# A change to a kernel

A Trainium2 kernel in raw Bass. Each change is traced through the code before it is run; then its result is given, and at the end why.

## The inputs

The reference program's inputs, by name, type and shape:

~~~text
x: float32 [3125, 256]
src: int32 [53125]
dst: int32 [53125]
edge_type_200: int32 [53125]
edge_weight: float32 [53125]
L0_gnn_Ws: float32 [4, 256, 64]
L0_gnn_bs: float32 [4, 64]
L0_gnn_aw: float32 [4, 129]
L0_gnn_ab: float32 [4]
L0_ffn_gate_w: float32 [256, 16]
L0_ffn_gate_b: float32 [16]
L0_ffn_w1: float32 [16, 256, 512]
L0_ffn_w2: float32 [16, 256, 512]
L0_ffn_w3: float32 [16, 512, 256]
L1_gnn_rel_emb: float32 [200, 256]
L1_gnn_weight_neighbor: float32 [256, 256]
L1_gnn_a: float32 [768, 1]
L1_gnn_W3: float32 [768, 768]
L1_gnn_loop_weight: float32 [256, 256]
L1_gnn_evolve_loop_weight: float32 [256, 256]
L1_ffn_attention_mask: float32 [8, 1, 1, 256]
L1_ffn_wr: float32 [256, 1]
L1_ffn_br: float32 [1]
L1_ffn_w1: float32 [256, 1024]
L1_ffn_b1: float32 [1024]
L1_ffn_w2: float32 [1024, 256]
L1_ffn_b2: float32 [256]
~~~

## The kernel

This version passes the check below. Parts that the changes do not touch are left out, as marked.

~~~python
# ... lines 1 to 6 stand in the diff
BF16 = mybir.dt.bfloat16
I32 = mybir.dt.int32
U32 = mybir.dt.uint32
I16 = mybir.dt.int16
ACT = mybir.ActivationFunctionType
AX = mybir.AxisListType
N, D, E, H, O = 3125, 256, 53125, 4, 64
NT = 200
P, NB = 125, 25
EC = E // P
EH = (E + 127) // 128 * 128
SL = 18
WIN = SL * 128
EP = E + WIN
NCH = NB * SL
# ... lines 22 to 25 left out
NX, HID = 16, 512
# ... lines 27 to 30 left out
FH = 1024
ST = (KSEL + 127) // 128
RH = 2 + 2 * D
RW = RH + D + 2
# ... lines 35 to 37 left out
class Lane:
    def __init__(self, sem):
        self.sem, self.count, self.ops, self.seen = sem, 0, [], {}
# ... lines 41 to 48 left out
    def sig(self, fn, *tickets):
        self.wait(*tickets)
        self.ops.append(lambda e: fn(e).then_inc(self.sem, 1))
        self.count += 1
        return self.sem, self.count
    def dma(self, slot, fn, *tickets):
        self.wait(*tickets)
        self.ops.append(lambda e: fn(e).then_inc(slot.sem, 16))
        slot.count += 16
        return slot.sem, slot.count
    @property
    def last(self):
        return self.sem, self.count
# ... lines 62 to 67 left out
    def guard(self, test, emit):
        at = self.count
        ops = self.collect(emit)
        self.ops.append(("if", test, ops, at, self.count - at))
    def run(self, e):
        def play(ops):
            for f in ops:
                if not isinstance(f, tuple):
                    f(e)
                elif f[0] == "if":
                    _, test, inner, at, signals = f
# ... lines 79 to 86 left out
                else:
                    _, turns, index, inner = f
# ... lines 89 to 102 left out
class Slot:
    def __init__(self, sem):
        self.sem, self.count = sem, 0
    @property
    def last(self):
        return self.sem, self.count
def gnn_ffn_kernel(nc, x, src, dst, etype, elem, Ws, bs, aw, ab, gate_w, gate_b, w1, w2, w3, rel, wn, a, W3,
                   loop_w, evolve_w, wr, br, fw1, fb1, fw2, fb2, out):
    ctx = ExitStack()
    with ctx:
        names = [0]
        def sb(scope, shape, dt, parts=None):
            names[0] += 1
            return scope.enter_context(nc.sbuf_tensor(f"t{names[0]}", list(shape), dt))
        def dram(name, shape, dt):
            return nc.dram_tensor(name, list(shape), dt).ap()
        def sem(name):
            return ctx.enter_context(nc.semaphore(name))
        PE, AC, DV, PO, SP = [Lane(sem(f"s_{n}")) for n in ("pe", "act", "dve", "pool", "sp")]
# ... lines 122 to 128 left out
        def weave(*gens):
            gens = list(gens)
            while gens:
                gens = [g for g in gens if next(g, gens) is not gens]
        def meet(*but):
            tickets = [q.last for q in lanes + [PX] + slots if q.count and q not in but]
            for q in lanes:
                q.wait(*tickets)
        class Slow:
            def __init__(self, name, start, turn):
# ... lines 139 to 143 left out
                first = Lane(sem(f"s_{name}_v")), Lane(sem(f"s_{name}_sp"))
                done = sem(f"s_{name}_done")
                ready = start(*first, own[0])
                def emit():
                    for q in self.qs:
                        q.ops.append(lambda e, q=q: (e.wait_ge(done, index[id(e)] + 1), e.sem_inc(q.spare, 1)))
                    turn(self.qs, own[1:], self.add, lambda e: index[id(e)])
                    self.qs[3].do(lambda e: e.sem_inc(done, 1), self.add.last)
                emit()
                for x in self.qs + own[1:] + [self.add]:
                    step[x.sem] = x.count
                for q, mine in zip(lanes, self.qs):
                    ops = [o for f, l in zip(first, (DV, SP)) if l is q for o in f.ops]
# ... lines 157 to 161 left out
        banks = [psum[:, i, :] for i in range(8)]
        def ts(q, out_, in_, s1, s2, op0, op1, *w, accum=None):
            kw = dict(accum_out=accum) if accum is not None else {}
            if op1 is None:
                return q.sig(lambda e: e.tensor_scalar(out_, in_, s1, None, op0, **kw), *w)
            return q.sig(lambda e: e.tensor_scalar(out_, in_, s1, s2, op0, op1, **kw), *w)
        def tt(q, out_, a_, b_, op, *w):
            return q.sig(lambda e: e.tensor_tensor(out_, a_, b_, op), *w)
        def stt(q, out_, a_, s, b_, op0, op1, *w, accum=None):
            kw = dict(accum_out=accum) if accum is not None else {}
            return q.sig(lambda e: e.scalar_tensor_tensor(out=out_, in0=a_, scalar=s, in1=b_, op0=op0, op1=op1, **kw), *w)
        def cp(q, out_, in_, *w):
            if q is AC:
                return q.sig(lambda e: e.activation(out_, in_, ACT.Copy), *w)
            return q.sig(lambda e: e.tensor_copy(out_, in_), *w)
        def act(out_, in_, func, *w, **kw):
            return AC.sig(lambda e: e.activation(out_, in_, func, **kw), *w)
# ... lines 179 to 184 left out
        def mm(out_, l, r, first, lastm, *w, sig=True, q=PE):
            fn = lambda e: e.matmul(out_, l, r, start=first, stop=lastm, skip_group_check=True)
            return q.sig(fn, *w) if sig else q.do(fn, *w)
# ... lines 188 to 199 left out
        class Ring:
            def __init__(self, tiles):
                self.tiles, self.used = tiles, []
            def dot(self, width, a_, s, b_, op0, op1, *w, accum):
                i, k = len(self.used), len(self.tiles)
                self.used.append(stt(DV, self.tiles[i % k][0:a_.shape[0], 0:width], a_, s, b_, op0, op1,
                                     *w, self.used[i - k] if i >= k else None, accum=accum))
                return self.used[-1]
        def floor_div(q, out_, in_, d, *w):
            t = ts(q, out_, in_, 0.5, 1.0 / d, ALU.add, ALU.mult, *w)
            t = ts(q, out_, out_, -0.5, MAGIC, ALU.add, ALU.add, t)
            return ts(q, out_, out_, MAGIC, None, ALU.subtract, None, t)
# ... lines 212 to 236 left out
        PO.sig(lambda e: e.affine_select(out=ident[:], in_=ident[:], compare_op=ALU.not_equal, fill=1.0, base=0,
                                         pattern=[[-1, 128]], channel_multiplier=1), t)
        PO.sig(lambda e: e.affine_select(out=tri_ge[:], in_=ones[:], compare_op=ALU.is_ge, fill=0.0, base=0,
                                         pattern=[[-1, 128]], channel_multiplier=1), t)
        PO.sig(lambda e: e.affine_select(out=tri_lt[:], in_=ones[:], compare_op=ALU.is_gt, fill=0.0, base=0,
                                         pattern=[[1, 128]], channel_multiplier=-1), t)
        PO.sig(lambda e: e.iota(iota_i[:], [[1, 128]], base=0, channel_multiplier=0))
        PO.sig(lambda e: e.iota(pidx_i[:], [[0, 1]], base=0, channel_multiplier=1))
        PO.sig(lambda e: e.iota(node_i[:], [[P, NB]], base=0, channel_multiplier=1))
        PO.sig(lambda e: e.iota(pat_i[:], [[P, NB]], base=0, channel_multiplier=0))
# ... lines 247 to 253 left out
        x_sb = sb(ctx, [P, NB, D], F32)
        src_c = sb(ctx, [128, NCH], F32)
        dst_c = sb(ctx, [128, NCH], F32)
        et_c = sb(ctx, [128, NCH], F32)
# ... lines 258 to 262 left out
        mv = sb(ctx, [P, NB, 2], F32)
        var = sb(ctx, [P, NB], F32)
        rstd = sb(ctx, [P, NB], F32)
        nscr = sb(ctx, [P, NB], F32)
        nbias = sb(ctx, [P, NB], F32)
        def rsqrt_steps(y, v, scr, *w):
# ... lines 269 to 272 left out
            for _ in range(3):
                t = tt(DV, scr, y, y, ALU.mult, t)
                yield t
                t = stt(DV, scr, scr, -0.5, v, ALU.mult, ALU.mult, t)
                yield t
                t = stt(DV, y, scr, 1.5, y, ALU.add, ALU.mult, t)
# ... lines 279 to 281 left out
        def stats(xs, mv, var, rstd, scr, bn, *w):
# ... lines 283 to 286 left out
            for i in range(k):
                DV.sig(lambda e, i=i: e.bn_aggr(mv[:, i, :], bn[:, i, :]), t)
            t = ts(DV, var, mv[:, :, 1], 1e-5, None, ALU.add, None, DV.last)
            return rsqrt(rstd, var, scr, t)
        wn_sb = sb(ctx, [128, 2, D], F32)
        rel_sb = sb(ctx, [100, 2, D], F32)
        fb1_sb = sb(ctx, [128, FH // 128], F32)
        fb2_b = sb(ctx, [128, D], F32)
        wr_b = sb(ctx, [128, D], F32)
        br_b = sb(ctx, [128, 1], F32)
        wsd = sb(ctx, [128, 3, D], F32)
        hrs = sb(ctx, [128, NCH], F32)
# ... lines 299 to 303 left out
        iota_h = sb(ctx, [128, 128], BF16)
# ... lines 305 to 308 left out
        el_c = sb(L0, [128, NCH], F32)
# ... lines 310 to 313 left out
        ce = sb(L0, [128, NCH, H], F32)
        hib = sb(L0, [128, NCH], F32)
        sdst = sb(L0, [128, NCH], F32)
# ... lines 317 to 340 left out
        def load_x(g):
            return load(SP, s_x[g], x_sb[:, 5 * g:5 * g + 5, :], x_v[:, 5 * g:5 * g + 5, :])
# ... lines 343 to 366 left out
        def scores_of_weights():
# ... lines 368 to 378 left out
            for h in range(H):
                for k in range(2):
                    mm(banks[4][:, 8 * k + 2 * h:8 * k + 2 * h + 2], wT[:, 2 * h + k, :], awT[:, 0:2, h], True, True, t, sig=False)
                t1 = mm(banks[4][0:1, 16 + 2 * h:18 + 2 * h], awT[:, 2, h:h + 1], awT[:, 0:2, h], True, True)
# ... lines 383 to 388 left out
            E_["bsa"] = mm(banks[6][:, 0:H], ones[0:1, :], bsa[:, 2, :], True, True, t)
# ... lines 390 to 404 left out
        sel = sb(L0a, [NB, NCH], F32)
# ... lines 406 to 412 left out
        vmask = sb(L0a, [128, NCH], F32)
# ... lines 414 to 421 left out
        PO.sig(lambda e: e.iota(b2304_i[:], [[0, 1]], base=0, channel_multiplier=WIN))
        PO.sig(lambda e: e.iota(woff_i[:], [[90 * 128, 5]], base=0, channel_multiplier=128))
        PO.sig(lambda e: e.iota(lim_i[:], [[P, NB]], base=P, channel_multiplier=0))
# ... lines 425 to 428 left out
        t = PO.sig(lambda e: e.affine_select(out=sel[:], in_=ones[0:NB, 0:1].broadcast_to([NB, NCH]),
                                             compare_op=ALU.is_ge, fill=0.0, base=0,
                                             pattern=[[1, NCH]], channel_multiplier=-SL), PO.last)
        t_wcon = PO.sig(lambda e: e.affine_select(out=sel[:], in_=sel[:], compare_op=ALU.is_ge, fill=0.0, base=SL - 1,
                                                  pattern=[[-1, NCH]], channel_multiplier=SL), t)
# ... lines 434 to 466 left out
        def edges():
            cp(DV, row16[:, 0, :], dst_i[:], t_dst)
            fill(DV, cnt[:], 0.0)
            used, first = [], DV.last
            for b in range(1, NB):
                used.append(ts(DV, junk[:, b % 4, :], row16[:, 0, :], float(P * b), 0.0, ALU.is_lt, ALU.add, first,
                               used[b - 5] if b >= 5 else None, accum=cnt[0:P, b:b + 1]))
# ... lines 474 to 486 left out
            t1 = mm(banks[7][0:NB, 0:1], cnt[0:P, 0:NB], ones[0:P, 0:1], True, True, t_cnt, t_const)
            t2 = mm(banks[7][:, 32:64], ones[0:P, :], cnt[0:P, :], True, True)
# ... lines 489 to 492 left out
            t = ts(DV, lo_t[:], lo_t[:], MAGIC, None, ALU.subtract, None, t)
            yield
            t3 = tt(DV, stc[:], banks[7][0:NB, 0:1], b2304[:], ALU.subtract, t1, t2, t_wcon)
            t6 = cp(DV, st_f[:], banks[7][:, 32:64], t2)
            for i in range(5):
                t4 = mm(banks[5][0:90, i:i + 1], sel[:, 90 * i:90 * i + 90], stc[:], True, True, t3, t_wcon)
# ... lines 499 to 507 left out
            t = stt(DV, row16[:, 2, :], lo_t[:], -float(P), rec[:, :, 0], ALU.mult, ALU.add, t, t_rc)
# ... lines 509 to 514 left out
            t8 = tt(DV, wide[0:1, 0:NB - 1], st_f[0:1, 1:NB], st_f[0:1, 0:NB - 1], ALU.subtract, t6)
# ... lines 516 to 523 left out
            t9 = stt(DV, more_i[:], more_f[:, 0, :], 0.0625, more_f[:, 1, :], ALU.mult, ALU.mult, t9)
# ... lines 525 to 530 left out
            t8 = mm(banks[7][:, 304:305], ones[0:1, :], wide[0:1, 27:28], True, True, t8, t3, t6)
# ... lines 532 to 542 left out
            while len(t_tr) < 10:
# ... lines 544 to 566 left out
            t = ts(DV, hib[:], hib[:], MAGIC, float(P), ALU.subtract, ALU.mult, t)
# ... lines 568 to 570 left out
            E_["sd"] = stt(DV, sdst[:], src_c[:], dump[:, 0:1], vmask[:], ALU.subtract, ALU.mult, t2, t_dump)
# ... lines 572 to 578 left out
        def norms(g, xn_g, *w):
# ... lines 580 to 599 left out
        def shift(b):
            t_xn.append(act(xn[:, b % 4, :], x_sb[:, b, :], ACT.Identity, t_nb[b // 5], t_tr[b - 4] if b >= 4 else None,
                            scale=rstd[:, b:b + 1], bias=nb0[:, b:b + 1]))
        def turn(b):
# ... lines 604 to 641 left out
        chain = edges()
        for _ in range(5):
# ... lines 644 to 729 left out
        S = sb(L0, [128, 8, FW], F32)
# ... lines 731 to 747 left out
        def near(b, k):
            p = b % 2
            w = slice(k * WIN // NEAR, (k + 1) * WIN // NEAR)
            T["near", b, k] = act(gap[:, k % 2, :], rows[:, p, 0, w], ACT.Abs, T["row", b, 0], t_nn, T.get("ohd'%d" % (k % 2)),
                                  bias=nnode[:, b:b + 1])
            T["ohd", b, k] = act(ohd[:, p, w], gap[:, k % 2, :], ACT.Relu, T["near", b, k], T.get(("G", SL * b - SL - 1)),
                                 bias=1.0, scale=-1.0)
# ... lines 755 to 767 left out
        def prep(q):
            b, j0, n = subs[q]
            p = b % 2
            def equal(j):
                c = j - b * SL
                T["eq", j] = stt(DV, eq[:, j % 20, :], rsrc[:, p, 128 * c:128 * c + 128], src_c[:, j:j + 1], tri_ge[:],
                                 ALU.is_equal, ALU.mult, T["row", b, 2], T.get(("S", j - 20)), t_const, tc, accum=ecnt[:, j:j + 1])
# ... lines 775 to 794 left out
        def table(q):
            b, j0, n = subs[q]
            for i in range(n):
                c = j0 + i - b * SL
                for k in range(3):
                    T["T", q] = mm(banks[7][:, 100 * i:100 * i + 100], ohl[:, b % 2, 128 * c:128 * c + 128],
                                   tab[:, k, :], k == 0, k == 2, T["ohl", b], t_tab, T.get(("tm", q - 1)),
                                   sig=(i == n - 1 and k == 2))
        def feats(j):
            b, c = j // SL, j % SL
            for k, f in enumerate((f_hi, f_lo)):
                T["G", j] = mm(banks[j % 4][:, 0:GW], ohd[:, b % 2, 128 * c:128 * c + 128], f[:, b, :], k == 0, k == 1,
                               T["ohd", b, (128 * c + 127) * NEAR // WIN], t_fl[-1], t_fh[-1], E_["ones"], T.get(("vals", j - 4)), sig=(k == 1))
        def score(j):
# ... lines 809 to 812 left out
            T["w", j] = T["w", j + 1] = act(zw[:, j // 2 % 3, 1], zw[:, j // 2 % 3, 0], ACT.Exp, T["z", j], T.get(("vals", j - 5)),
                                            scale=-0.05)
        def weigh(j):
            v = lambda ap: ap.rearrange("p (h o) -> p h o", h=H)
            T["vals", j] = stt(DV, v(vals[:, j % 3, :]), zw[:, j // 2 % 3, 1, j % 2, :].unsqueeze(2).broadcast_to([128, H, O + 1]), 1.0,
                               v(banks[j % 4][:, 0:FW]), ALU.min, ALU.mult, T["w", j], T["G", j], T.get(("S", j - 3)))
        def merge(j):
            T["S", j] = mm(banks[4 + j % 3][:, 0:FW], eq[:, j % 20, :], vals[:, j % 3, :], True, True, T["vals", j], T["eq", j],
                           T.get(("Sc", j - 3)))
        def add(j):
# ... lines 823 to 832 left out
            if j == NCH - 1:
                T["add", j] = landed(NB - 1, s_last0)
        load(SP, s_wl, fb2_b[:], fb2.rearrange("(o d) -> o d", o=1).broadcast_to([128, D]))
        load(SP, s_wl, wr_b[:], wr.rearrange("d o -> o d").broadcast_to([128, D]))
# ... lines 837 to 849 left out
        for j in range(NCH):
            q, i, n = chunk_sub[j]
            if j + 3 < NCH:
# ... lines 853 to 860 left out
            if j % 2 == 0 and j + 3 < NCH:
# ... lines 862 to 868 left out
        t_sums = [s.last for s in s_add] + [T["add", NCH - 1]]
        meet()
        L0.close()
        LB = ctx.enter_context(ExitStack())
        lw = sb(LB, [128, 2, 2 * D], F32)
# ... lines 874 to 900 left out
        oh = big(2, NX, NB)
# ... lines 902 to 927 left out
        t_rep, t_half, t_sum, t_nb1, t_xn, t_tr, t_xT, t_lm, t_lg, t_xl, t_oh = [[] for _ in range(11)]
        fill(PO, keep[:], 1.0)
        t_keep = fill(PO, keep[:, :, 0:1], 0.0, PO.last)
        PO.sig(lambda e: e.iota(dest_i[:], [[0, 2], [P, NB]], base=1, channel_multiplier=1))
        PO.sig(lambda e: e.iota(spare_i[:], [[0, MT]], base=N + 1, channel_multiplier=1))
# ... lines 933 to 945 left out
        def sum_up(g):
# ... lines 947 to 959 left out
            xg = x_sb[:, 5 * g:5 * g + 5, :].rearrange("p k (h o) -> p k h o", h=H)
            t_sum.append(tt(DV, xg, xg, h4[:, :, :, 0:O], ALU.add, t))
        def moments1(g, t_in, t_out):
            s5 = slice(5 * g, 5 * g + 5)
            for i in range(5):
                t = DV.sig(lambda e, i=i: e.bn_stats(bn[:, i, :], x_sb[:, 5 * g + i, :]), t_in[g],
                           t_out[g - 1] if g else None)
                yield
            for i in range(5):
                DV.sig(lambda e, i=i: e.bn_aggr(mv[:, 5 * g + i, :], bn[:, i, :]), t)
                yield
            t = ts(DV, var[:, s5], mv[:, s5, 1], 1e-5, None, ALU.add, None, DV.last)
            yield
            for t in rsqrt_steps(rstd[:, s5], var[:, s5], nscr[:, s5], t):
                yield
            t_out.append(stt(DV, nbias[:, s5], mv[:, s5, 0], -1.0, rstd[:, s5], ALU.mult, ALU.mult, t))
        def norm1(g):
            p = g % 2
            for b in range(5 * g, 5 * g + 7):
                if b < 5 * g + 5:
                    t_xn.append(act(xn1[:, p, b - 5 * g, :], x_sb[:, b, :], ACT.Identity, t_nb1[g], t_tr[5 * g - 6] if g >= 2 else None,
                                    t_xl[g - 2] if g >= 2 else None, scale=rstd[:, b:b + 1], bias=nbias[:, b:b + 1]))
# ... lines 982 to 985 left out
            load(SP, s_x1, d_x2[625 * g:625 * g + 625].rearrange("(k p) d -> p k d", p=P), x_sb[:, 5 * g:5 * g + 5, :], t_sum[g])
# ... lines 987 to 994 left out
        def gate(b):
            g, i = b // 5, b % 5
            for k in range(2):
                t = mm(banks[3 + g % 3][0:P, NX * i:NX * i + NX], xT1[:, b % 3, k, :], gw[:, k, :], k == 0, k == 1, t_xT[b], t_gw,
                       t_lg[g - 3] if g >= 3 else None, sig=(k == 1))
            t_lm.append(t)
        def choose(g):
            for _ in range(6):
# ... lines 1003 to 1012 left out
            t = tt(DV, lg, lg, be(mx[:, s5]), ALU.subtract, t)
# ... lines 1014 to 1033 left out
            for k in range(2):
                t = tt(DV, oh[:, k, :, s5], ie, ef[:, k, s5].unsqueeze(1).broadcast_to([P, NX, 5]), ALU.is_equal, t2)
# ... lines 1036 to 1039 left out
            t_oh.append(tt(DV, both[:, :, s5], oh[:, 0, :, s5], oh[:, 1, :, s5], ALU.add, t))
# ... lines 1041 to 1058 left out
        load(SP, s_lw, lw[:, :, 0:D], loop_w.rearrange("(k p) d -> p k d", p=128))
        t_lw = load(SP, s_lw, lw[:, :, D:2 * D], evolve_w.rearrange("(k p) d -> p k d", p=128))
# ... lines 1061 to 1063 left out
        t1 = mm(banks[0][0:P, 0:NX], tri_lt[0:P, 0:P], tot[:], True, True, t_tot, t_xT[-1])
        t2 = mm(banks[1][:, 0:NX], ones[0:P, :], tot[:], True, True, t_xT[-1])
# ... lines 1066 to 1069 left out
        t = tt(DV, tbeg[:], tend[:], ntile[:], ALU.subtract, t)
        t = stt(DV, off[:], tbeg[0:P, :], 128.0, banks[0][0:P, 0:NX], ALU.mult, ALU.add, t, t1)
        t = stt(DV, both[:], incl[:], -1.0, off[:].unsqueeze(2).broadcast_to([P, NX, NB]), ALU.add, ALU.add, t)
        for k in range(2):
            t1 = tt(DV, oh[:, k], oh[:, k], both[:], ALU.mult, t)
            red(DV, pos[:, k, :], oh[:, k].rearrange("p e b -> p b e"), ALU.add, t1)
        t = floor_div(DV, tl[:], pos[:], 128, DV.last)
        t_ln = stt(DV, ln[:], tl[:], -128.0, pos[:], ALU.mult, ALU.add, t)
        bt = lambda ap: ap.unsqueeze(2).broadcast_to([P, NB, MT])
        t_ot = []
        for k in range(2):
            t = tt(DV, ot[:, k, :, 1, :], iota[0:P, 0:MT].unsqueeze(1).broadcast_to([P, NB, MT]), bt(tl[:, k, :]),
                   ALU.is_equal, t_ln)
            t1 = tt(DV, ot[:, k, :, 0, :], ot[:, k, :, 1, :], bt(dest[:, k, :]), ALU.mult, t, t_dest)
            t_ot.append((t1, tt(PO, ot[:, k, :, 1, :], ot[:, k, :, 1, :], bt(gg[:, k, :]), ALU.mult, t, t1)))
        def tile_table():
            t = tt(DV, cmp_[:], tend[0:1, :].unsqueeze(1).broadcast_to([1, MT, NX]),
                   iota[0:1, 0:MT].unsqueeze(2).broadcast_to([1, MT, NX]), ALU.is_le, t_tend)
            t2 = stt(DV, puts[:], iota[0:1, 0:4], -1.0, tend[0:1, NX - 1:NX].broadcast_to([1, 4]), ALU.mult, ALU.add, t_tend)
# ... lines 1089 to 1094 left out
            for out_, in_, d, w in ((te[:, 1, :], te[:, 0, :], WR, t), (puts[:], puts[:], 4, t2)):
# ... lines 1096 to 1099 left out
                t3 = ts(DV, out_, out_, MAGIC, None, ALU.subtract, None, w)
                yield
            t1 = stt(DV, te[:, 1, :], te[:, 1, :], -float(WR), te[:, 0, :], ALU.mult, ALU.add, t3)
# ... lines 1103 to 1111 left out
        def lists():
            for i in range(2 * NB):
# ... lines 1114 to 1116 left out
                if i % 4 == 3:
                    t = act(og[:], iota[0:P, :], ACT.Abs, w, AC.last, scale=-1.0, bias=ln[:, k, b:b + 1])
                    t = act(o, og[:], ACT.Relu, t, scale=-1.0, bias=1.0)
                else:
                    t = ts(DV, o, iota[0:P, :], ln[:, k, b:b + 1], None, ALU.is_equal, None, w)
                t_l.append(mm(banks[2][:, 0:2 * MT], o, ot[:, k, b].rearrange("p s t -> p (s t)"), i == 0, i == 2 * NB - 1, t,
# ... lines 1123 to 1128 left out
        t1 = ts(DV, lt[:, 0, :], lst[:, 0, :], -1.0, 0.0, ALU.add, ALU.max, t)
        t_gidx = cp(DV, gidx[:], lt[:, 0, :], t1)
        t2 = stt(DV, lt[:, 1, :], lst[:, 0, :], 0.5, spare[:], ALU.is_lt, ALU.mult, t, t_dest)
        t2 = stt(DV, lt[:, 1, :], lst[:, 0, :], -1.0, lt[:, 1, :], ALU.add, ALU.add, t2)
# ... lines 1133 to 1139 left out
        fb1_r = sb(M3, [FH // 128, 128], F32)
# ... lines 1141 to 1207 left out
        def weigh_y(t):
            U["ye", t] = act(ye[:, t % 4, :], banks[6 + t % 2][:, 0:D], ACT.Copy, U["Y", t], U.get(("put", t - 4)),
                             scale=gwt[:, t:t + 1])
# ... lines 1211 to 1213 left out
        def weights_1():
# ... lines 1215 to 1217 left out
            PO.sig(lambda e: e.iota(iota2_i[:], [[1, NT]], base=0, channel_multiplier=0))
            L_["iota2"] = cp(PO, iota2[:], iota2_i[:], PO.last)
            cp(PO, iota2_h[:], iota2_i[:])
            L_["iota_h"] = cp(PO, iota_h[:], iota_i[:])
# ... lines 1222 to 1228 left out
            for k in range(6):
                t = stt(DV, junk1[:, k % 2, :], W3_sb[:, k, :], 1.0, a_b[:], ALU.mult, ALU.mult, t_w3,
                        U.get("junk1"), accum=wcol[:, k:k + 1])
# ... lines 1232 to 1235 left out
            for k0, k1 in ((0, 4), (4, 6)):
                for k in range(k0, k1):
                    t1 = mm(bank[:, 128 * (k - k0):128 * (k - k0) + 128], wcol[:, k:k + 1].broadcast_to([128, 128]), ident[:],
# ... lines 1239 to 1241 left out
            t = tr(bank[:, 0:FH // 128], fb1_r[:], ident[0:FH // 128, 0:FH // 128], t_w3, U["bank0"], q=PX)
            L_["fb1"] = evac(fb1_sb[:], bank[:, 0:FH // 128], t)
            yield
            for i in range(2):
                t = stt(DV, junk1[0:100, i, 0:D], rel_sb[:, i, :], 1.0, wsd[0:100, 2, :], ALU.mult, ALU.mult, L_["wsd"], t_wr,
                        U["junk%d" % (1 - i)], accum=hrc[:, i:i + 1])
# ... lines 1248 to 1253 left out
            for i in range(2):
                t1 = mm(bank[:, 100 * i:100 * i + 100], hrc[:, i:i + 1].broadcast_to([100, 128]), ident[0:100, 0:100],
# ... lines 1256 to 1258 left out
            for i in range(2):
                for k in range(2):
                    t1 = mm(bank[0:100, D * i:D * i + D], relT[:, k, i, :], wn_sb[:, k, :], k == 0, k == 1, t_relT, t_wr,
# ... lines 1262 to 1267 left out
        for t in range(-2, MT + 1):
# ... lines 1269 to 1289 left out
            if t >= 0 and next(beside, beside) is beside:
                u, n = t - DOT0, MT0 - DOT0
                for j in range(NCH * u // n, min(NCH, NCH * (u + 1) // n)) if u >= 0 else ():
                    ring6.dot(NT, iota2[:], et_c[:, j:j + 1], hr_b[:], ALU.is_equal, ALU.mult, L_["hrb"], L_["iota2"],
                              accum=hrs[:, j:j + 1])
# ... lines 1295 to 1313 left out
        L1 = ctx.enter_context(ExitStack())
        loops = sb(L1, [P, NB, 2 * D], F32)
        hd = sb(L1, [P, NB], F32)
        dstl = sb(L1, [128, NCH], F32)
        L1a = ctx.enter_context(ExitStack())
        h2 = sb(L1a, [P, 2, 5, D], F32)
        rest = sb(L1a, [P, 2, 5, D], F32)
        row2 = sb(L1a, [P, 2, 5, RW // 2], F32)
        row2_h = row2[:].bitcast(BF16)
# ... lines 1323 to 1325 left out
        t_nb2, t_hn, t_hi, t_rest, t_sc, t_hst, t_ht, t_hT, t_lp, t_lo = [[] for _ in range(10)]
        t_x2 = [load(SP, s_x2[g], x_sb[:, 5 * g:5 * g + 5, :], d_x2[625 * g:625 * g + 625].rearrange("(k p) d -> p k d", p=P), t_put)
                for g in range(5)]
        t_one = fill(PO, row2_h[:, :, :, RW - 2:RW], 1.0)
        wsd_c = wcol[:, 0:4].rearrange("p (s k) -> p k s", k=2)
        t = tt(DV, dstl[:].rearrange("p (b c) -> p b c", c=SL), dst_c[:].rearrange("p (b c) -> p b c", c=SL),
               pat[:].unsqueeze(2).broadcast_to([128, NB, SL]), ALU.subtract)
        t_dstl = stt(DV, dstl[:], slow[:, 0:1].broadcast_to([128, NCH]), 65536.0, dstl[:], ALU.mult, ALU.add, t)
        def norm2(g):
            p = g % 2
            for b in range(5 * g, 5 * g + 7):
# ... lines 1337 to 1342 stand in the diff
                    loop_product(b - 2)
        def turn2(b):
            for k in range(2):
                t = tr(banks[b % 3][:, k * P:k * P + P], h2[:, (b // 5) % 2, b % 5, 128 * k:128 * k + 128], ident[0:P, 0:P],
                       t_hn[b], t_hT[b - 3] if b >= 3 else None, sig=(k == 1))
            t_ht.append(t)
            t_hT.append(cp(AC, hT[:, b % 3].rearrange("p k n -> p (k n)"), banks[b % 3][:, 0:2 * P], t,
                           t_lp[b - 3] if b >= 3 else None))
        def loop_product(b):
            g, i = b // 5, b % 5
            for k in range(2):
                mm(banks[6 + g % 2][0:P, 2 * i:2 * i + 2], hT[:, b % 3, k, :], wsd_c[:, k, :], k == 0, k == 1, t_hT[b],
                   t_sc[g - 2] if g >= 2 else None, sig=False)
            for k in range(2):
                t = mm(banks[3 + b % 3][0:P, :], hT[:, b % 3, k, :], lw[:, k, :], k == 0, k == 1, t_lw,
                       t_lo[b - 3] if b >= 3 else None, sig=(k == 1))
            t_lp.append(t)
            t_lo.append(cp(AC, loops[:, b, :], banks[3 + b % 3][0:P, :], t))
# ... lines 1361 to 1368 stand in the diff
            t = cp(DV, mid, rest[:, p], t, t_hst[g - 2] if g >= 2 else None)
            yield
            t = tt(DV, lo, rest[:, p], mid, ALU.subtract, t)
            yield
            sc2 = banks[6 + g % 2][0:P, 0:10].rearrange("p (b s) -> p b s", s=2)
# ... lines 1374 to 1380 stand in the diff
                norm2(g)
                weave(rows2(g))
        t_rows = [s.last for s in s_h]
        meet()
        L1a.close()
        wt = sb(L1, [P, NB], F32)
# ... lines 1387 to 1409 left out
        def turn1_(qs, own, add, index):
# ... lines 1411 to 1416 left out
            for h_, r_, w in ((h_src, r_src, t1), (h_dst, r_dst, t2)):
                lo, mid, hi = [r_[:].bitcast(BF16)[:, 2 + D * i:2 + D * i + D] for i in range(3)]
                t = tt(dv, h_[:], lo, mid, ALU.add, w)
                t = tt(dv, h_[:], h_[:], hi, ALU.add, t)
            stt(dv, jk1[:, 0, :], h_dst[:], 1.0, wsd[:, 1, :], ALU.mult, ALU.mult, t, accum=s1[:, 0:1])
            t = stt(dv, jk1[:, 1, :], r_row[:], 1.0, wsd[:, 2, :], ALU.mult, ALU.mult, t3, accum=s1[:, 1:2])
            t = tt(dv, s1[:, 0:1], s1[:, 0:1], s1[:, 1:2], ALU.add, t)
            t = tt(dv, s1[:, 0:1], s1[:, 0:1], r_src[:, 0:1], ALU.add, t, t1)
            t = stt(dv, s1[:, 0:1], s1[:, 0:1], 0.01, s1[:, 0:1], ALU.mult, ALU.max, t)
            t = ac.sig(lambda e: e.activation(s1[:, 1:2], s1[:, 0:1], ACT.Exp), t)
            t = dv.sig(lambda e: e.reciprocal(s1[:, 2:3], s1[:, 1:2]), t)
            t = tt(dv, val1[:, D:D + 1], s1[:, 1:2], s1[:, 2:3], ALU.mult, t)
            t1 = tt(dv, r_row[:], r_row[:], h_src[:], ALU.add, t, t3)
            t = ts(dv, val1[:, 0:D], r_row[:], val1[:, D:D + 1], None, ALU.mult, None, t, t1)
            put_sums(pe, ac, po, add, d_agg, same1, val1, sum1, ri1, t, t_eq, t_ri)
        Slow("b", start1, turn1_)
# ... lines 1433 to 1441 stand in the diff
        load(SP, s_wf, fw1_sb[:], fw1.rearrange("(k p) h -> p k h", p=128))
# ... lines 1443 to 1449 stand in the diff
        junk3 = sb(L1, [128, 4, P], BF16)
        ring3 = Ring([junk3[:, i, :] for i in range(4)])
        agg = sb(L1, [P, 2, SW], F32)
# ... lines 1453 to 1461 stand in the diff
        key_i = sb(L1, [P, 2, NB], I32)
        key1 = sb(L1, [P, 2, NB], F32)
        half = sb(L1, [P, NB], F32)
        bound = sb(L1, [128, 2, 1], F32)
        cand = sb(L1, [128, 31], F32)
        more1 = agg[:].rearrange("p i f -> p (i f)")[:, 0:32 * NB // 2].bitcast(BF16)[:, 0:31 * NB].rearrange("p (n b) -> p n b", b=NB)
        cnt1 = sb(L1, [P, 31], F32)
        passed = sb(L1, [128, 31], F32)
        digit = sb(L1, [128, 1], F32)
        flags = sb(L1, [P, 2, NB], F32)
        upto = sb(L1, [P, 2, NB], F32)
        taken = sb(L1, [P, NB], F32)
        s_msg = [slot(f"s_msg{i}") for i in range(RB)]
        s_out = slot("s_out")
        a_slow = sb(L1, [P, D + 1], F32)
        s_slow = sem("s_slow")
        s_last1 = Slot(sem("s_last1"))
        V = {}
# ... lines 1480 to 1482 left out
        SS, EX, AL, NA = range(4)
        def fetch_row(j):
            fn = lambda e: e.indirect_dma_start(msg[:, j % RB, 0:RW // 2], None, d_h,
                                                bass.IndirectOffsetOnAxis(ap=src_r[:, j:j + 1], axis=0))
            w = t_srci, t_gap, V.get(("sum", j - RB)), *t_rows
            if j % SL == SL - 1:
                more(j // SL, s_last1, fn, *w)
            else:
                V["row", j] = PO.dma(s_msg[j % RB], fn, *w)
            if j % SL == 2 and j > SL:
                V["row", j - 3] = landed(j // SL - 1, s_last1)
            if j == NCH - 1:
                V["row", j] = landed(NB - 1, s_last1)
        def hd_row(b):
            assert 3 not in held
            V["hdp", b] = mm(banks[3][:, 256:256 + P], hd[:, b:b + 1].broadcast_to([P, 128]), ident[0:P, 0:P],
# ... lines 1499 to 1501 left out
        def look(j):
            b = j // SL
            V["et", j] = ts(DV, msg_h[:, j % RB, RW:RW + NT], iota2_h[:], et_c[:, j:j + 1], None, ALU.is_equal, None,
                            V.get(("sum", j - RB)))
            V["look", j] = ring3.dot(P, iota[:, 0:P], dstl[:, j:j + 1], hd_b[:, b % 2, :], ALU.is_equal, ALU.mult, V["hdb", b],
                                     t_dstl, accum=hds[:, j:j + 1])
        def alphas(q):
            j0 = q * SUB
            js = slice(j0, j0 + SUB)
            v = lambda i: sc[:, q % NS, i, :]
            t = tt(DV, v(SS), hds[:, js], hrs[:, js], ALU.add, V["look", j0 + SUB - 1], V.get(("oh", j0 - (NS - 1) * SUB - 1)))
            yield
            s0 = j0 % RB
            t = tt(DV, v(SS), v(SS), msg[:, s0:s0 + SUB, 0], ALU.add, t,
                   *[V["row", j] for j in range(j0, j0 + SUB)])
            yield
            t = stt(DV, v(SS), v(SS), 0.01, v(SS), ALU.mult, ALU.max, t)
            V["ex", q] = act(v(EX), v(SS), ACT.Exp, t)
        def weights_of(q):
            v = lambda i: sc[:, q % NS, i, :]
            t = rcp(v(SS), v(EX), V["ex", q])
            yield
            t = tt(DV, v(AL), v(EX), v(SS), ALU.mult, t)
# ... lines 1525 to 1537 stand in the diff
            p = b % 2
            def get(b=b):
                SP.ops.append(lambda e: e.wait_ge(*V["agg", b]))
                SP.ops.append(lambda e: e.dma_start(a_slow[:], d_agg[P * b:P * b + P]).then_inc(s_slow, 16))
            def take(b=b):
                DV.ops.append(lambda e: e.wait_ge(s_slow, 16 * b + 16))
                DV.ops.append(lambda e: e.tensor_tensor(agg[:, p, 0:D], agg[:, p, 0:D], a_slow[:, 0:D], ALU.add))
# ... lines 1545 to 1548 left out
        def finish(b):
# ... lines 1550 to 1552 left out
            V["agg", b] = act(agg[:, p, :], banks[p][0:P, 0:SW], ACT.Copy, V["sum", b * SL + SL - 1], V.get(("vT", b - 2)),
                              V.get(("deg", b - 2)), scale=-1.0)
# ... lines 1555 to 1569 left out
            cp(AC, aggT[:, p].rearrange("p k n -> p (k n)"), banks[2][:, 0:2 * P], t, V.get(("mm", b - 2)))
# ... lines 1571 to 1578 left out
            for k in range(2):
                mm(banks[3][0:P, 0:D], aggT[:, p, k, :], wn_sb[:, k, :], k == 0, False, V["aggT", b], V.get("bank3"), sig=False)
            for k in range(2):
                t1 = mm(banks[3][0:P, 0:D], vT[:, p, k, :], relwn[:, k, :], False, k == 1, sig=(k == 1))
            V["mm", b] = t1
            xb = x_sb[:, b, :]
            t = stt(DV, xb, loops[:, b, 0:D], deg[:, p, 0:1], xb, ALU.mult, ALU.add, t)
            yield
            t = stt(DV, xb, loops[:, b, D:2 * D], deg[:, p, 1:2], xb, ALU.mult, ALU.add, t)
# ... lines 1588 to 1590 left out
            V["bank3"] = V["x3", b] = stt(DV, xb, banks[3][0:P, 0:D], 0.0, xb, ALU.max, ALU.add, t, V["mm", b])
            yield
        def norm3(i, b0, b1):
            p, n = i % 2, b1 - b0
            s = slice(b0, b1)
            t = V["x3", b1 - 1]
            for b in range(b0, b1):
                t1 = DV.sig(lambda e, b=b: e.bn_stats(bn[:, b - b0, :], x_sb[:, b, :]), t, V.get(("mv", i - 1)))
                yield
            for b in range(b0, b1):
                V["mv", i] = DV.sig(lambda e, b=b: e.bn_aggr(mv[:, b, :], bn[:, b - b0, :]), t1)
            t = ts(DV, var[:, s], mv[:, s, 1], 1e-5, None, ALU.add, None, V["mv", i])
# ... lines 1603 to 1621 stand in the diff
            p, n = i % 2, b1 - b0
            w = P * n
            for b in range(b0, b1):
                k0 = b - b0
                while 2 in held:
                    yield
                for k in range(2):
                    t = tr(banks[2][:, P * k:P * k + P], xn3[:, p, k0, 128 * k:128 * k + 128], ident[0:P, 0:P], V["xn3", b],
                           V.get("bank2"), sig=(k == 1))
                if b == b1 - 1:
                    V["turn", i] = t
                V["bank2"] = t = cp(AC, xT3[:, :, P * k0:P * k0 + P], banks[2][:, 0:2 * P].rearrange("p (k n) -> p k n", k=2), t,
                                    V.get(("up", i - 1)))
                yield
            m0 = 0
            per = 4 // n
            while m0 < FH // 128:
                ms = range(m0, min(m0 + 4 * per, FH // 128))
                for m in ms:
                    bank = 4 + (m - m0) // per
                    o = banks[bank][:, w * ((m - m0) % per):w * ((m - m0) % per) + w]
# ... lines 1643 to 1650 stand in the diff
                    bank = 4 + (m - m0) // per
                    o = banks[bank][:, w * ((m - m0) % per):w * ((m - m0) % per) + w]
                    t2 = act(gf[:, m, 0:w], o, ACT.Gelu_apprx_tanh, t1, V.get(("down", i - 1)), bias=fb1_sb[:, m:m + 1])
                for bank in range(4, 8):
                    V["bank%d" % bank] = t2
                yield
                m0 = ms[-1] + 1
            yield
            for b in range(b0, b1):
                k0 = b - b0
                bank = 4 + k0
                for m in range(FH // 128):
                    t = mm(banks[bank][0:P, 0:D], gf[:, m, P * k0:P * k0 + P], fw2_sb[:, m, :], m == 0, m == FH // 128 - 1,
                           t2, V.get("bank%d" % bank), sig=(m == FH // 128 - 1))
                    if m % 2:
# ... lines 1666 to 1672 stand in the diff
        for j in range(RB):
            fetch_row(j)
        hd_row(0)
# ... lines 1676 to 1688 stand in the diff
                while ("sum", b * SL + SL - 1) not in V:
                    yield
                yield from finish(b)
                if b + 1 == GROUPS[i][1]:
                    norms.append(norm3(i, *GROUPS[i]))
                    i += 1
        norms, pending, tails = [], [], [steps()]
        def advance(*kinds):
            for gens in kinds:
# ... lines 1698 to 1709 stand in the diff
                if j + (LEAD + 1) * SUB < NCH:
                    look(j + (LEAD + 1) * SUB)
# ... lines 1712 to 1724 stand in the diff
            t1 = ts(DV, key_i[:, 0, :], bits, 1, 16, ALU.logical_shift_left, ALU.logical_shift_right, t)
            t1 = ts(DV, key_i[:, 1, :], bits, 0x7fff, None, ALU.bitwise_and, None, t)
            t2 = ts(DV, half[:], wt[:], 0.0, 0.5, ALU.is_ge, ALU.subtract, t)
            t1 = cp(DV, key1[:], key_i[:], t1)
            t = stt(DV, key1[:], key1[:], 2.0, half[:].unsqueeze(1).broadcast_to([P, 2, NB]), ALU.mult, ALU.mult, t1, t2)
            for i, steps_ in enumerate(((4096, 256, 16, 1), (4096, 256, 16, 1))):
                bnd = bound[:, i, :]
                t_b = fill(DV, bnd, -65536.0 if i == 0 else -32768.0)
                if i:
                    t = ts(DV, key1[:, 0, :], key1[:, 0, :], bound[0:P, 0, :], 131072.0, ALU.subtract, ALU.mult, t)
                    t = tt(DV, key1[:, 1, :], key1[:, 1, :], key1[:, 0, :], ALU.add, t)
                t_key = t
                for k, step in enumerate(steps_):
# ... lines 1738 to 1742 left out
                    t = mm(banks[0][:, 0:n], ones[0:P, :], cnt1[:, 0:n], True, True, t)
                    yield
                    yield
                    t = ts(DV, passed[:, 0:n], banks[0][:, 0:n], KSEL - 0.5, 0.0, ALU.is_gt, ALU.add, t, accum=digit[:])
                    t_b = t = stt(DV, bnd, digit[:], float(step), bnd, ALU.mult, ALU.add, t)
            ts(DV, flags[:, 0, :], key1[:, 1, :], bound[0:P, 1, :], None, ALU.is_gt, None, t)
            t_fl = ts(DV, flags[:, 1, :], key1[:, 1, :], bound[0:P, 1, :], None, ALU.is_equal, None)
            fl = lambda ap: ap.rearrange("p i b -> p (i b)")
            t1 = mm(banks[0][0:P, 0:2 * NB], ones[0:P, 0:P], fl(flags[:]), True, True, t_fl)
            t2 = mm(banks[1][0:P, 0:2 * NB], tri_lt[0:P, 0:P], fl(flags[:]), True, True)
# ... lines 1753 to 1756 left out
            t = tt(DV, up_, up_, banks[0][0:P, NB:2 * NB], ALU.subtract, t)
            t = tt(DV, up_, up_, banks[1][0:P, NB:2 * NB], ALU.add, t, t2)
            t = stt(DV, taken[:], up_, KSEL - 0.5, flags[:, 1, :], ALU.is_lt, ALU.mult, t)
            t = tt(DV, taken[:], taken[:], flags[:, 0, :], ALU.add, t)
            V["taken"] = tt(DV, taken[:], taken[:], wt[:], ALU.mult, t)
        weave(select(), (None for layer in pending for _ in layer))
        for g in (0, 1, 2, 3, 4):
            for b in range(5 * g, 5 * g + 5):
# ... lines 1765 to 1773 stand in the diff
        block.sync(SP.run)
        block.gpsimd(PO.run)
        block.vector(DV.run)
        block.scalar(AC.run)
        block.tensor(PE.run)
_INS = ["x", "src", "dst", "edge_type_200", "edge_weight", "L0_gnn_Ws", "L0_gnn_bs", "L0_gnn_aw", "L0_gnn_ab",
        "L0_ffn_gate_w", "L0_ffn_gate_b", "L0_ffn_w1", "L0_ffn_w2", "L0_ffn_w3", "L1_gnn_rel_emb",
# ... lines 1781 to 1783 left out
def kernel(**inputs):
    import numpy as _np
    import concourse.bacc as _bacc
    from concourse import mybir as _mybir
    from concourse.bass_utils import run_bass_kernel_spmd as _run
# ... lines 1789 to 1801 left out
~~~

## The check

Each version is built for the chip and then run in the instruction-level simulator with its race detector on. The run must end, and the outputs must be finite and agree with the reference within bounds. A version can fail by a data race, a semaphore race, a deadlock, NaN or inf, wrong values, a read of memory that it has not written, or a refusal by the build. The simulator fills memory that was never written with NaN and refuses most reads of bytes that still belong to an earlier tile. The race detector takes semaphore waits and drains, with what follows from them, as order. Queue order serves between TensorE's matmuls and transposes, except in the row-tile case below; on another engine it does not order a compute instruction's write after an earlier compute instruction's read, whatever the distance. It also counts as data races, when nothing orders them, two engines on one PSUM bank and 32-partition quadrant, reads included; two matmuls from different row tiles of one tiling mode into one bank and quadrant; and two Pool instructions in which different Q7 cores both read or both write the same 16 partitions, the cores being counted from each operand's start partition. A wait on an engine's compute instruction covers its earlier compute instructions. Most reads of SBUF or PSUM bytes last written under another tensor's name are refused, padding included.

## Change 1, to the kernel above

~~~diff
--- before.py
+++ after.py
@@ -1,6 +1,7 @@
 import concourse.bass as bass
 from concourse import mybir
 from concourse.alu_op_type import AluOpType as ALU
+import itertools
 from contextlib import ExitStack
 F32 = mybir.dt.float32
 F32R = mybir.dt.float32r
@@ -1337,6 +1338,8 @@
                 if b < 5 * g + 5:
                     t_hn.append(act(h2[:, p, b - 5 * g, :], x_sb[:, b, :], ACT.Identity, t_nb2[g], t_ht[5 * g - 6] if g >= 2 else None,
                                     t_rest[g - 2] if g >= 2 else None, scale=rstd[:, b:b + 1], bias=nbias[:, b:b + 1]))
+                    t_hi.append(act(row2_h[:, p, b - 5 * g, RH:RH + D], x_sb[:, b, :], ACT.Identity, t_hst[g - 2] if g >= 2 else None,
+                                    scale=rstd[:, b:b + 1], bias=nbias[:, b:b + 1]))
                 if 5 * g < b < 5 * g + 6:
                     turn2(b - 1)
                 if b >= 5 * g + 2:
@@ -1361,8 +1364,7 @@
         def rows2(g):
             p = g % 2
             lo, mid, hi = [row2_h[:, p, :, 2 + D * i:2 + D * i + D] for i in range(3)]
-            t_hi.append(cp(PO, hi, h2[:, p], t_hn[5 * g + 4], t_hst[g - 2] if g >= 2 else None))
-            t = tt(PO, rest[:, p], h2[:, p], hi, ALU.subtract, t_hi[g])
+            t = tt(PO, rest[:, p], h2[:, p], hi, ALU.subtract, t_hi[5 * g + 4])
             t_rest.append(t)
             yield
             yield
@@ -1374,7 +1376,7 @@
             cp(DV, row2[:, p, :, 0:1], sc2[:, :, 0:1], t_lp[5 * g + 4], t_hst[g - 2] if g >= 2 else None)
             t_sc.append(cp(DV, hd[:, 5 * g:5 * g + 5], sc2[:, :, 1]))
             t_hst.append(load(SP, s_h[p], d_h[625 * g:625 * g + 625].rearrange("(k p) d -> p k d", p=P), row2[:, p], t_sc[g], t,
-                              t_hi[g], t_one))
+                              t_hi[5 * g + 4], t_one))
         for g in range(-1, 5):
             weave(*([moments1(g + 1, t_x2, t_nb2)] if g + 1 < 5 else []))
             if g >= 0:
@@ -1433,9 +1435,9 @@
         LS.close()
         SUB = 3
         NSUB = NCH // SUB
-        LEAD = 4
+        LEAD = 5
         NS = LEAD + 3
-        RB = 7 * SUB
+        RB = 8 * SUB
         fw1_sb = sb(L1, [128, 2, FH], F32)
         fw2_sb = sb(L1, [128, FH // 128, D], F32)
         s_wf = slot("s_wf")
@@ -1443,7 +1445,7 @@
         t_wf = load(SP, s_wf, fw2_sb[:], fw2.rearrange("(k p) d -> p k d", p=128))
         msg = sb(L1, [128, RB, (RW + NT) // 2], F32)
         msg_h = msg[:].bitcast(BF16)
-        ohe = sb(L1, [128, 12, 128], BF16)
+        ohe = sb(L1, [128, 14, 128], BF16)
         hd_b = sb(L1, [128, 2, P], F32)
         hds = sb(L1, [128, NCH], F32)
         sc = sb(L1, [128, NS, 4, SUB], F32)
@@ -1453,9 +1455,9 @@
         aggT = sb(L1, [128, 2, 2, P], F32)
         vT = sb(L1, [100, 2, 2, P], F32)
         deg = sb(L1, [P, 2, 2], F32)
-        xn3 = sb(L1, [P, 2, 4, D], F32)
-        xT3 = lw[:].rearrange("p k d -> p (k d)")[:, 0:8 * P].rearrange("p (k n) -> p k n", k=2)
-        gf = sb(L1, [128, FH // 128, 4 * P], F32)
+        xn3 = sb(L1, [P, 2, 2, D], F32)
+        xT3 = lw[:].rearrange("p k d -> p (k d)")[:, 0:4 * P].rearrange("p (k n) -> p k n", k=2)
+        gf = sb(L1, [128, FH // 128, 2 * P], F32)
         junk4 = sb(L1, [P, 2, D], BF16)
         ring4 = Ring([junk4[:, i, :] for i in range(2)])
         src_r = sb(L1, [128, NCH], I32)
@@ -1525,13 +1527,14 @@
             yield
             V["al", q] = stt(DV, v(NA), v(AL), -2.0, v(AL), ALU.add, ALU.mult, t)
         def dst_row(j):
+            V["one", j] = ts(DV, ohe[:, j % 14, :], iota_h[:], dstl[:, j:j + 1], None, ALU.is_equal, None, V.get(("sum", j - 14)), t_dstl)
+        def weigh_row(j):
             q, i = j // SUB, j % SUB
-            V["oh", j] = ts(DV, ohe[:, j % 12, 0:P], iota_h[:, 0:P], dstl[:, j:j + 1], sc[:, q % NS, NA, i:i + 1], ALU.is_equal,
-                            ALU.mult, V["al", q], V.get(("sum", j - 12)), t_dstl)
+            V["oh", j] = act(ohe[:, j % 14, :], ohe[:, j % 14, :], ACT.Copy, V["one", j], V["al", q], scale=sc[:, q % NS, NA, i:i + 1])
         def sum_rows(j):
             b, c = j // SL, j % SL
             for first, width in ((RH, SW), (2 + D, D), (2, D)):
-                V["sum", j] = mm(banks[b % 2][0:P, 0:width], ohe[:, j % 12, 0:P], msg_h[:, j % RB, first:first + width],
+                V["sum", j] = mm(banks[b % 2][0:P, 0:width], ohe[:, j % 14, 0:P], msg_h[:, j % RB, first:first + width],
                                  c == 0 and first == RH, c == SL - 1 and first == 2,
                                  V["oh", j], V["row", j], V["et", j], V.get(("agg", b - 2)), sig=(first == 2))
         def from_slow(b):
@@ -1603,19 +1606,21 @@
             yield
             for t in rsqrt_steps(rstd[:, s], var[:, s], nscr[:, s], t):
                 yield
-            t = stt(DV, nbias[:, s], mv[:, s, 0], -1.0, rstd[:, s], ALU.mult, ALU.mult, t)
+            t1 = stt(DV, nbias[:, s], mv[:, s, 0], -1.0, rstd[:, s], ALU.mult, ALU.mult, t)
+            t = ts(DV, nscr[:, s], rstd[:, s], 1.0, None, ALU.add, None, t)
+            yield
             while i >= 2 and ("turn", i - 2) not in V:
                 yield
             for b in range(b0, b1):
-                V["xn3", b] = act(xn3[:, p, b - b0, :], x_sb[:, b, :], ACT.Identity, t, V.get(("turn", i - 2)), V.get(("base", i - 2)),
+                V["xn3", b] = act(xn3[:, p, b - b0, :], x_sb[:, b, :], ACT.Identity, t1, V.get(("turn", i - 2)), V.get(("dot", i - 2)),
                                   scale=rstd[:, b:b + 1], bias=nbias[:, b:b + 1])
+                V["base", b] = act(loops[:, b, D:2 * D], x_sb[:, b, :], ACT.Identity, t, V["x3", b], scale=nscr[:, b:b + 1],
+                                   bias=nbias[:, b:b + 1])
                 yield
             pending.append(last_layer(i, b0, b1))
             for b in range(b0, b1):
                 f = xn3[:, p, b - b0, :]
-                t = ring4.dot(D, f, 1.0, wr_b[0:P, :], ALU.mult, ALU.mult, V["xn3", b], accum=wt[:, b:b + 1])
-                yield
-                V["base", i] = tt(DV, loops[:, b, D:2 * D], x_sb[:, b, :], f, ALU.add, V["xn3", b], V["x3", b])
+                V["dot", i] = t = ring4.dot(D, f, 1.0, wr_b[0:P, :], ALU.mult, ALU.mult, V["xn3", b], accum=wt[:, b:b + 1])
                 yield
             V["wt", i] = tt(DV, wt[:, s], wt[:, s], br_b[0:P, 0:1].broadcast_to([P, n]), ALU.add, t)
         def last_layer(i, b0, b1):
@@ -1643,8 +1648,8 @@
                     for k in range(2):
                         t1 = mm(o, fw1_sb[:, k, 128 * m:128 * m + 128], xT3[:, k, 0:w], k == 0, k == 1, t, t_wf,
                                 V.get("bank%d" % bank), sig=(k == 1))
-                        if n > 1 or (k == 1 and m % 2):
-                            yield
+                    if n > 1 or m % 2:
+                        yield
                 V["up", i] = t1
                 yield
                 for m in ms:
@@ -1666,7 +1671,7 @@
                         yield
                 V["down", i] = t
                 V["bank%d" % bank] = V["y", b] = tt(DV, loops[:, b, 0:D], banks[bank][0:P, 0:D], fb2_b[0:P, :], ALU.add, t, V["x3", b])
-        GROUPS = [(0, 4), (4, 8), (8, 12), (12, 16), (16, 20), (20, 22), (22, 23), (23, 24), (24, 25)]
+        GROUPS = [(b, b + 2) for b in range(0, 22, 2)] + [(22, 23), (23, 24), (24, 25)]
         slow_test = lambda e: slow_in[id(e)] > 0
         for q in (SP, DV):
             q.do(lambda e: slow_in.__setitem__(id(e), e.value_load(st_i[0:1, 26:27], min_val=0, max_val=E)))
@@ -1676,13 +1681,13 @@
         for j in range(LEAD * SUB + SUB):
             look(j)
         for q in range(LEAD):
-            for _ in alphas(q):
-                pass
-            if q < 2:
-                for _ in weights_of(q):
+            for f in (alphas(q), *([weights_of(q)] if q < 3 else [])):
+                for _ in f:
                     pass
-        for j in range(SUB):
+        for j in range(3 * SUB):
             dst_row(j)
+        for j in range(2 * SUB):
+            weigh_row(j)
         def steps():
             i = 0
             for b in range(NB):
@@ -1698,12 +1703,12 @@
                 if gens and next(gens[0], gens) is gens:
                     gens.pop(0)
         for q in range(NSUB):
-            chain = [f for f in ((alphas(q + LEAD) if q + LEAD < NSUB else None), (weights_of(q + 2) if q + 2 < NSUB else None)) if f]
+            chain = [f for f in ((alphas(q + LEAD) if q + LEAD < NSUB else None), (weights_of(q + 3) if q + 3 < NSUB else None)) if f]
             if q % 6 == 0 and q // 6 + 1 < NB:
                 hd_row(q // 6 + 1)
             for j in range(q * SUB, q * SUB + SUB):
-                if j + SUB < NCH:
-                    dst_row(j + SUB)
+                if j + 2 * SUB < NCH:
+                    weigh_row(j + 2 * SUB)
                 sum_rows(j)
                 if j + RB < NCH:
                     fetch_row(j + RB)
@@ -1712,13 +1717,18 @@
                 for f in chain:
                     next(f, None)
                 advance(tails, norms)
-                if j % 9 % 2 == 0:
+                if j + 3 * SUB < NCH:
+                    dst_row(j + 3 * SUB)
+                advance(norms)
+                if j % 5 % 2 == 0:
                     advance(pending)
             for f in chain:
                 for _ in f:
                     pass
-        while tails or norms:
-            advance(tails, norms, pending)
+        for i in itertools.count():
+            if not tails and not norms:
+                break
+            advance(tails, norms, *([pending] if i % 4 == 0 else []))
         def select():
             t = V["wt", len(GROUPS) - 1]
             bits = wt[:].bitcast(I32)
@@ -1765,9 +1775,9 @@
                 y, base = loops[:, b, 0:D], loops[:, b, D:2 * D]
                 if g % 2:
                     t = act(y, y, ACT.Copy, V["taken"], V["y", b], scale=taken[:, b:b + 1])
-                    t = tt(PO, x_sb[:, b, :], y, base, ALU.add, t)
+                    t = tt(PO, x_sb[:, b, :], y, base, ALU.add, t, V["base", b])
                 else:
-                    t = stt(DV, x_sb[:, b, :], y, taken[:, b:b + 1], base, ALU.mult, ALU.add, V["taken"], V["y", b])
+                    t = stt(DV, x_sb[:, b, :], y, taken[:, b:b + 1], base, ALU.mult, ALU.add, V["taken"], V["y", b], V["base", b])
             load(SP, s_out, out[625 * g:625 * g + 625].rearrange("(k p) f -> p k f", p=P), x_sb[:, 5 * g:5 * g + 5, :], t)
         meet()
         block = ctx.enter_context(nc.Block())
~~~

### Trace

1. The diff, in order.
 - `import itertools`.
 - `norm2`: a new AC act writes `row2_h[..., RH:RH+D]`, so `t_hi` now has one entry per block.
 - `rows2`: the Pool copy is gone. `rest` and the `t_hst` store wait `t_hi[5*g+4]`.
 - `LEAD` 4 to 5, so `NS` is 8. `RB` goes 21 to 24, and `msg` and `s_msg` grow with it.
 - `ohe` goes to 14 slots; `xn3`, `xT3` and `gf` shrink to two blocks.
 - `dst_row` splits into a DV compare (`"one"`) and an in-place AC scaling (`"oh"`).
 - `norm3`: base moves to AC using `nscr`; `("dot", i)` replaces `("base", i)`.
 - `last_layer` yield moved; `GROUPS` becomes 14 groups; prologue, main-loop and drain pacing change.
 - The output loop waits `V["base", b]`.

2. `hi` bytes. `hi` is `2 + 2*D` on, and `RH = 2 + 2*D`, so the bytes are the same. The new act names only `t_hst[g-2]`, but on AC it follows the `t_hn` act that waited `t_nb2[g]`, so rstd and nbias are ready. `t_hi[5*g+4]` exists when `rows2(g)` runs, because `norm2(g)` is emitted first.

3. Removing `cp(PO, hi, ...)` also removes Pool's own wait on `t_hst[g-2]`. Can Pool overwrite `rest[:, p]` while DV still reads it for group g-2? The subtraction waits `t_hi[5g+4]`, on AC, which waited `t_hst[g-2]`. That store waited `t`, the `lo` subtraction, last reader of `rest`. The order holds through the chain, which the detector accepts. `h2` being read by Pool is covered too: the AC wait on `t_hi[5g+4]` also covers `t_hn[5g+4]`.

4. Space, per partition. `msg`: RW = 772, 486 words, 1944 B × 3 = +5832. `ohe` +512, `sc` +48. `xn3` -4096, `gf` -8000. The net is about -5.7 KB, so no space fault. Three semaphores are added; the full count is in left-out lines.

5. Rows. `fetch_row` 0..23 run first. Row 17 goes through `more` and gets its ticket at j=20. Does any reader look it up too early? At iteration q, `alphas(q+5)` reads rows to 3q+17, whose ticket needs the fetch of 3q+20 at most; fetches already reach 3q+23. The last row, 449, gets its ticket from `landed(NB - 1, ...)`. Refilling slot j%24 waits `("sum", j)`, emitted just before it.

6. `look(j+18)` now always lands in block b+1. Is `("hdb", b+1)` there? At j=18b, `hd_row(b+1)` is emitted at the head of q=6b, before that iteration's look. The prologue's looks 0..17 are all block 0. The bound is tight but met. Its wait `("sum", j+18-24)` = `("sum", j-6)` exists.

7. `sc` ring of 8. `alphas` for j0 waits `("oh", j0-7*3-1)` = j0-22. The last reader of slot q-8 is chunk 3(q-8)+2 = j0-22, exactly. That key is at most 3q-7 when q+5 is emitted, while `weigh_row` has gone past 3q+2. The ticket is now AC's, which is right, since AC reads NA.

8. `ohe`. The prologue writes one-hots 0..8 and scales 0..5, with weights for q = 0, 1, 2. Iteration 0 scales 6..8 with `al` 2, from the prologue; iteration 1 scales 9..11 with `al` 3, made in iteration 0 by `weights_of(3)`. A middle trip, q=50: chunk 156 uses `al` 52, made at q=49. The last trips stop at `j + 6 < 450`, after chunk 449. `dst_row(j+9)` overwrites slot (j-5)%14 and waits `("sum", j-5)`, already emitted; that matmul waited `"oh"`, which waited `"one"`. So the DV rewrite follows both the AC write and the PE read.

9. Operands. The compare uses all 128 columns of `iota_h`, a [128,128] tile filled by Pool earlier; the matmul still takes `0:P`. The AC scale is a per-partition `sc` column. Rounding is one product to bf16, as before.

10. `norm3`. `nscr[:, s]` gets rstd + 1 after the last rsqrt ticket, so the Newton scratch reads are over. The base act writes `loops[:, b, D:2*D]`, which DV reads in `finish`; it waits `V["x3", b]`, later on DV. It waits `t`, issued after nbias on DV, so both inputs are done. Its value, x(1+rstd)+nbias, equals x+xn.

11. Is `xn3[:, p]` reuse protected without the old `("base", i-2)`? Readers are PE transposes (`("turn", i-2)`, held for by the `while`) and the DV dots. `("dot", i-2)` is the last dot of a generator that finished earlier, since `advance` runs only `gens[0]`. Both readers are covered.

12. `last_layer`, n=2: `per` = 2, ms = 0..7, banks 4..7, offsets 0 and 250, end 500 ≤ 512. n=1: `per` = 4, banks 4 and 5, end 500. `xT3` has 250 columns per k, `gf` 250. Does the second `start` in a bank spoil the first? The Trainium skill's PSUM page says first_mm clears bits, not data, and m's k=1 is issued before m+1's start, so sums stand. Down products wait `t2`, the last gelu, plus the bank's ticket; `gf` rewrite waits `("down", i-1)`.

13. Pacing. Groups cover 0..21 in pairs, then 22, 23, 24; `("wt", 13)` is what `select` takes. In the drain, `pending` advances every fourth turn, so a `norm3` spinning on `("turn", i-2)` gets it and the loop ends. Leftover layers drain in `weave(select(), ...)` on banks 2 and 4..7, while select's printed matmuls use 0 and 1. Every ticket comes from an earlier emission, so no cycle appears. `finish` still gets one advance per j, so `assert 3 not in held` sees its old timing as far as the printed lines go.

14. Output. `x_sb[:, b]` is overwritten by Pool or DV while AC once read it for xn3 and base. `V["base", b]` is waited in both branches and is later on AC than the xn3 act, so both reads are covered.

15. No fault stands. The riskiest new access is the in-place AC scaling of `ohe`, closed by `V["one", j], V["al", q]` ahead of it and `V.get(("sum", j - 14))` behind it. Left-out lines in `finish` and the semaphore count carry the remaining doubt. The forecast is a pass.

Verdict before the run: it passes the check (chance of passing: 86 in 100).

### Result

The version passed the check.

## Why change 1 passed

A near version failed with a data race:

~~~text
RaceCondition: Single-core race (core 0)
READ(t209) without proper synchronization with prior op WRITE(t209) which is Activation instruction #1792, but this READ is only synchronized with Activation instructions through #1790.
Prior Instruction I-22490 : ACT Activation wait:S[s_dve]>=2863 out=[dt.bfloat16@t209_set:[[1792, 128], [1, 128]]] in=[dt.bfloat16@t209_set:[[1792, 128], [1, 128]], 0, dt.float32@t212_set+59:[[96, 128], [1, 1]], 0] func=ActivationFunctionType.Copy  update:S[s_act]++1
[cut]
~~~

From that version to this one:

~~~diff
--- before.py
+++ after.py
@@ -1535,5 +1535,5 @@
             b, c = j // SL, j % SL
             for first, width in ((RH, SW), (2 + D, D), (2, D)):
-                V["sum", j] = mm(banks[b % 2][0:P, 0:width], ohe[:, j % 12, 0:P], msg_h[:, j % RB, first:first + width],
+                V["sum", j] = mm(banks[b % 2][0:P, 0:width], ohe[:, j % 14, 0:P], msg_h[:, j % RB, first:first + width],
                                  c == 0 and first == RH, c == SL - 1 and first == 2,
                                  V["oh", j], V["row", j], V["et", j], V.get(("agg", b - 2)), sig=(first == 2))
~~~

The easiest place to break was the `ohe` ring. Its depth stands in the writers `dst_row` and `weigh_row`, in the guard `("sum", j - 14)`, in the tile's shape and in the reader in `sum_rows`. All must agree. In the passing version the reader takes `ohe[:, j % 14, 0:P]`, so its wait on `V["oh", j]` covers the very slot it reads.

The near version read `ohe[:, j % 12, 0:P]`. For j below 12 the two agree. At j=12 the matmul reads slot 0, while chunk 12 lies in slot 12.

The message's write fits this. t209 has a row of 1792 = 14 × 128 elements and starts at slot 0. The scale at +59 in rows of 96 is 4 × 12 + 3 × 3 + 2, so q % 8 = 4 and i = 2: chunk 14, whose slot is 0. `weigh_row(14)` is emitted at j=8, before `sum_rows(12)`. It comes two activations after `weigh_row(12)`, which matches 1792 against 1790. The reader is likely the chunk 12 matmul; the message prints only READ(t209).

The deciding rule comes from the message: a wait orders Activation work only through the instruction waited for. The slot mismatch comes from the code. That it would also sum the wrong one-hot is not run.

On a chip. No chip run of this version is shown, and a pass in the simulator leaves that open.

The trace in hindsight. Step 8 decided it: slots modulo 14, `dst_row(j+9)` rewriting slot (j-5)%14 behind `("sum", j-5)`, and the matmul behind `"oh"`. It took the reader's slot as given and did not quote `j % 14` in `sum_rows`, the term the near version shows to matter; step 15 likewise names the two waits only. The result settles, for the simulator, the doubts left in steps 4, 13 and 15: the semaphore count, the assertion in `hd_row`, and the lines of `finish`, all of which rested on lines left out.

To carry over. When a change deepens a hand-indexed ring, check that the tile's shape, each writer, each reader and the reuse wait all use the new depth, and try the first index where the old and new modulus differ (here j=12).
